# A change to a kernel

A Trainium2 kernel in raw Bass. Each change is traced through the code before it is run; then its result is given, and at the end why.

## The inputs

From the reference program:

~~~python
kernel_name = 'mk_gnn_preln_d2_gnn_r64_4d40ad'
~~~

The reference program's inputs, by name, type and shape:

~~~text
x: float32 [100000, 64]
src: int32 [25000]
dst: int32 [25000]
edge_attr_8: float32 [25000, 8]
L0_gnn_Wq: float32 [64, 64]
L0_gnn_Wk: float32 [64, 64]
L0_gnn_Wv: float32 [64, 64]
L1_gnn_W1l: float32 [64, 128]
L1_gnn_b1: float32 [128]
L1_gnn_W1r: float32 [64, 128]
L1_gnn_W2l: float32 [128, 64]
L1_gnn_b2: float32 [64]
L1_gnn_W2r: float32 [128, 64]
~~~

## The kernel

This version passes the check below. Parts that the changes do not touch are left out, as marked.

~~~python
import concourse.bass as bass
from concourse import mybir
from contextlib import ExitStack
N, E, D, HEADS, HID = 100000, 25000, 64, 4, 128
HD = D // HEADS
P = 128
COLS = -(-E // P)
TILES = 4
ROUNDS = COLS // TILES
W = D + HEADS
PAD_KEY = N + TILES * P
TABLE = -(-(PAD_KEY + 1) // (ROUNDS * P // 4)) * (ROUNDS * P // 4)
EPS = 1e-5
ROWS = 16
# ... lines 15 to 17 left out
NB = 4
# ... lines 19 to 25 left out
LO = 256
HI = (N - 1) // LO + 1
# ... lines 28 to 32 left out
assert FINDS * FIND_TILES == COLS and FIND_FROM + FINDS <= ROUNDS
R8 = 8
UNIT = P * R8
UNITS = N // UNIT
UTAIL = (N - UNITS * UNIT) // R8
# ... lines 38 to 45 stand in the diff
def gnn_kernel(nc, x, src, dst, Wq, Wk, Wv, W1l, b1, W1r, W2l, b2, W2r, out):
    fp32, bf16, i32 = mybir.dt.float32, mybir.dt.bfloat16, mybir.dt.int32
    ALU, ACT, AX = mybir.AluOpType, mybir.ActivationFunctionType, mybir.AxisListType
    V, A, T = nc.vector, nc.scalar, nc.tensor
    ctx = ExitStack()
    with ctx:
        def sb(name, shape, dt=fp32):
            return ctx.enter_context(nc.sbuf_tensor(name, shape, dt))
        def pb(name, shape, dt=fp32):
            return ctx.enter_context(nc.psum_tensor(name, shape, dt))
        def sem(name):
            return ctx.enter_context(nc.semaphore(name))
        def two(make, name, *shape):
            return [make(f"{name}{n}", *shape) for n in range(2)]
        def ring(make, name, *shape):
            return [make(f"{name}{n}", *shape) for n in range(NB)]
# ... lines 62 to 69 left out
        zeros = work[:, :]
# ... lines 71 to 75 left out
        w2r = sb("w2r", [P, D])
        b1c = sb("b1c", [P, 1])
        b2f = sb("b2f", [3, D])
# ... lines 79 to 81 left out
        b2rows = sb("b2rows", [3, R8, D], bf16)
        ones3 = sb("ones3", [3, P], bf16)
        src_key = sb("src_key", [P, ROUNDS, TILES], i32)
        dst_key = sb("dst_key", [P, ROUNDS, TILES], i32)
        spare = sb("spare", [P, ROUNDS, TILES], i32)
        x_rows = sb("x_rows", [P, ROUNDS, 2 * TILES], i32)
        keys_f = sb("keys_f", [P, 2 * ROUNDS, 2 * TILES])
        dst_row = sb("dst_row", [P, ROUNDS, TILES], i32)
        part_i = sb("part_i", [P, COLS], i32)
        lo_f = sb("lo_f", [P, COLS])
        hi_f = sb("hi_f", [P, COLS])
# ... lines 93 to 98 stand in the diff
        big = sb("big", [P, 2 * ROUNDS * TILES * D])
        free = big[:, 0:ROUNDS * TILES * D]
        edge = big[:, ROUNDS * TILES * D:].rearrange("p (i t d) -> p i t d", t=TILES, d=D)
        slots = big[:].rearrange("p (i w) -> p i w", i=ROUNDS)
        cat_e = big[:].rearrange("p (i t e d) -> p i t e d", i=ROUNDS, t=TILES, e=2)
        at = 0
        x_early = []
        for _n in EARLY:
            x_early.append(free[:, at:at + TILES * 2 * D].rearrange("p (j e d) -> p j e d", e=2, d=D))
            at += TILES * 2 * D
# ... lines 109 to 119 left out
        high_at = at
        high = [free[:, high_at + n * HIST_TILES * (HI + 1) // 2:high_at + (n + 1) * HIST_TILES * (HI + 1) // 2].bitcast(bf16)
                .rearrange("p (t w) -> p t w", t=HIST_TILES) for n in range(2)]
        lo_row = [free[:, high_at + n * FIND_TILES * P // 2:high_at + (n + 1) * FIND_TILES * P // 2].bitcast(bf16) for n in range(2)]
        found = [free[:, high_at + FIND_TILES * P + n * HI:high_at + FIND_TILES * P + (n + 1) * HI] for n in range(2)]
        at += HIST_TILES * (HI + 1)
        count_i = free[:, at:at + HI + 1].bitcast(i32)
        at += HI + 1
        count_f = free[:, at:at + HI + 1]
        at += HI + 1
# ... lines 130 to 136 stand in the diff
        pushed = sb("pushed", [P, TILES])
        sums = ring(sb, "sums", [P, TILES * W])
        sum_row = ring(sb, "sum_row", [P, TILES], i32)
        stats = sb("stats", [P, ROWS, 6])
        mean2 = sb("mean2", [P, ROWS])
        diff = sb("diff", [P, ROWS])
        ssq = sb("ssq", [P, ROWS])
        ssq2 = sb("ssq2", [P, ROWS])
        logv = sb("logv", [P, ROWS])
        rstd = sb("rstd", [P, ROWS])
# ... lines 147 to 150 left out
        gT = two(sb, "gT", [P, 4 * P])
        h_mid, h_pair = (t[:].rearrange("p (j e d) -> p j e d", e=2, d=D) for t in gT)
# ... lines 153 to 158 left out
        vals = two(sb, "vals", [P, TILES, W])
        z_inv = sb("z_inv", [P, TILES, HEADS])
        x1_e = sb("x1_e", [P, TILES, D])
# ... lines 162 to 176 stand in the diff
        HIST, KEYS_T = bank[:, 6:8, :], bank[:, 6, :]
        CATT, G = bank[:, 0:2, :], [bank[:, 2, :], bank[:, 3, :]]
        MSG, LAST_SUMS, Y = bank[:, 4, :], bank[:, 5, :], [bank[:, 6, :], bank[:, 7, :]]
# ... lines 180 to 188 stand in the diff
        hist_copied, hist_split = sem("hist_copied"), sem("hist_split")
        lo_row_in = two(sem, "lo_row_in")
        lowT_ready, find_done, found_read = sem("lowT_ready"), sem("find_done"), sem("found_read")
        key_flat, key_rows_out = sem("keys_flat"), sem("key_rows_stored")
        key_row_in = two(sem, "key_row_in")
        same_done, sum_done = sem("same_done"), sem("sum_done")
        sums_ready, row_ready = sem("sums_ready"), sem("sum_row_ready")
        scattered = sem("scattered")
        waits_met = sem("waits_met")
        got_early = [sem(f"got_x_early{n}") for n in range(len(EARLY))]
        got_x, got_att, got_agg = ring(sem, "got_x"), ring(sem, "got_att"), two(sem, "got_agg")
        agg_here = sem("agg_batches_here")
        ssq_ready, rstd_ready = sem("ssq_ready"), sem("rstd_ready")
        h_ready, hT_done, hT_copied = sem("h_ready"), sem("hT_done"), sem("hT_copied")
        qkv_done, q_copied, att_ready, exp_ready = sem("qkv_done"), sem("q_copied"), sem("att_ready"), sem("exp_ready")
        vals_ready, kept_x, kept_h = sem("vals_ready"), sem("kept_x"), sem("kept_h")
        xm_ready, he_ready = sem("x_centred"), sem("h_edge_ready")
        loaded = [sem(f"chunk_loaded{n}") for n in range(NB)]
        stored = [sem(f"chunk_stored{n}") for n in range(NB)]
        x1_ready = sem("x1_ready")
# ... lines 209 to 219 stand in the diff
        def unit_of(t, u):
            if u == UNITS:
                return t[UNITS * UNIT:N, :].rearrange("(p r) w -> p (r w)", r=R8)
            return t[u * UNIT:(u + 1) * UNIT, :].rearrange("(p r) w -> p (r w)", r=R8)
        def unit_rows(tile, u):
            return tile[0:UTAIL if u == UNITS else P]
        def bcast(col, inner):
            return col.unsqueeze(len(col.shape)).broadcast_to([*col.shape, inner])
# ... lines 228 to 230 left out
            elsewhere = len([e for e in EARLY if e < i and e % NB == i % NB])
            return x_pair[i % NB], got_x[i % NB], (i // NB + 1 - elsewhere) * 128
# ... lines 233 to 245 stand in the diff
        ALL = DIRECT + KEPT + LAST
        SAGE, OUT = ROUNDS, 2 * ROUNDS
        block = ctx.enter_context(nc.Block())
        @block.sync
        def _(sp):
            last = E - (P - 1) * COLS
            for key, given in ((src_key, src), (dst_key, dst)):
                flat = key[:].rearrange("p a b -> p (a b)")
                if key is src_key:
                    sp.wait_ge(s_fill, 2)
                sp.dma_start(flat[0:P - 1, :], given[0:(P - 1) * COLS].rearrange("(p c) -> p c", c=COLS)).then_inc(s_keys, 16)
                sp.dma_start(flat[P - 1:P, 0:last], given[(P - 1) * COLS:E].rearrange("(p c) -> p c", p=1)).then_inc(s_keys, 16)
            sp.wait_ge(s_fill, 3)
# ... lines 259 to 265 stand in the diff
                                  for t in (att_sums, agg_sums))
            with sp.Fori(0, ROUNDS) as c:
                sp.dma_start(att_flat[c], zeros).then_inc(s_z0, 16)
# ... lines 269 to 271 left out
            def load_lo_row(r):
# ... lines 273 to 275 left out
                if r >= 2:
                    sp.wait_ge(lowT_ready, r - 1)
# ... lines 278 to 293 stand in the diff
                sp.dma_start(chunk_rows(xb[c % NB], c), x_chunks[c - 1] if c else x_t).then_inc(loaded[c % NB], 16)
            def load_sums(c):
                sp.dma_start(chunk_rows(tb[c % NB], c), att_chunks[c - 1] if c else att_t).then_inc(loaded[c % NB], 16)
# ... lines 297 to 299 left out
            sp.wait_ge(scattered, 64 * SAGE)
            for c in range(NB - 1):
                load_sums(c)
# ... lines 303 to 322 stand in the diff
                    sp.wait_ge(catT_done, node_group(s - NB, 1) + 1)
                sp.dma_start(unit_rows(cat[s % NB], s)[:, :, 0, :], unit_of(agg_sums, s).rearrange("p (r d) -> p r d", d=D)).then_inc(agg_in[s % NB], 16)
            def load_key_row(i):
                b = OUT + i
                sp.wait_ge(same_done, b - 1)
                sp.dma_start(key_row[b % 2][:], key_row_of(SAGE + i)).then_inc(key_row_in[b % 2], 16)
# ... lines 329 to 400 stand in the diff
            G_.memset(src_key[:], PAD_KEY).then_inc(s_fill, 1)
            G_.memset(dst_key[:], PAD_KEY).then_inc(s_fill, 1)
            G_.memset(wqkv[:], 0.0).then_inc(s_fill, 1)
            G_.memset(zeros, 0.0).then_inc(s_fill, 1)
            G_.memset(ident[:], 0.0).then_inc(s_plain, 1)
            G_.memset(upto[:], 1.0).then_inc(s_plain, 1)
# ... lines 407 to 412 stand in the diff
            G_.affine_select(out=upto[:, (TILES - 1) * P:], in_=upto[:, (TILES - 1) * P:], compare_op=ALU.is_ge, fill=0.0, base=0,
                             pattern=[[-1, P]], channel_multiplier=1).then_inc(s_mask, 1)
            def after_waits():
                pool.sem_inc(waits_met, 1)
            def gather(to, table, row, s):
                pool.indirect_dma_start(out=to, out_offset=None, in_=table,
                                        in_offset=bass.IndirectOffsetOnAxis(ap=row, axis=0)).then_inc(s, 16)
            def scatter(b, table, row_of, values):
                pool.wait_ge(sums_ready, b + 1)
                if b < OUT:
                    pool.wait_ge(row_ready, b + 1)
                if b:
                    pool.wait_ge(scattered, 64 * b)
                after_waits()
                for j in range(TILES):
                    pool.indirect_dma_start(out=table, out_offset=bass.IndirectOffsetOnAxis(ap=row_of(j), axis=0),
                                            in_=values[:, j, :], in_offset=None, compute_op=ALU.add).then_inc(scattered, 16)
# ... lines 430 to 437 left out
            def gather_x(i, those=range(2 * TILES)):
                to, landed, _ = pair_of(i)
# ... lines 440 to 459 left out
            for i in range(LATE + 1, ROUNDS):
                pool.wait_ge(h_ready, i - NB + 1)
                pool.wait_ge(kept_x, i - NB + 1)
                after_waits()
# ... lines 464 to 467 left out
            pool.wait_ge(scattered, 64 * SAGE)
            pool.wait_ge(s_z1, 16 * ROUNDS)
            for i in range(ROUNDS):
                if i >= NB:
                    pool.wait_ge(he_ready, i - NB + 1)
                after_waits()
# ... lines 474 to 484 left out
            pool.wait_ge(scattered, 64 * OUT)
            for b in range(AHEAD):
                for j in range(TILES):
# ... lines 488 to 498 stand in the diff
                    agg_batch_here(b - 1)
                scatter_out(i)
# ... lines 501 to 511 stand in the diff
            def mark(ins):
                nonlocal steps
                ins.then_inc(v_step, 1)
                steps += 1
                return steps
            def link(ins):
                dve.wait_ge(v_step, mark(ins))
            V.memset(eps[:], EPS).then_inc(s_ones, 1)
            V.memset(ones3[:], 1.0).then_inc(s_ones, 1)
# ... lines 521 to 527 stand in the diff
                V.tensor_scalar(x_rows[:, 0:ROUNDS, one], key[:], float(N - 1), None, ALU.min).then_inc(x_rows_ready, 1)
                V.tensor_copy(half[:, :, 0:TILES], key[:])
# ... lines 530 to 535 left out
            link(V.tensor_scalar(part_i[:], flat_key, 8, None, ALU.logical_shift_right))
            V.tensor_copy(lane[:], lane_i[:])
# ... lines 538 to 544 stand in the diff
            link(V.tensor_tensor(b2rest[:, 1, :], b2rest[:, 0, :], b2part[:, 1, :], ALU.subtract))
            link(V.tensor_copy(b2part[:, 2, :], b2rest[:, 1, :]))
            link(V.tensor_scalar(b2sel[:], b2part[:, 0, :], ident[0:3, 0:1], None, ALU.mult))
            for n in (1, 2):
                link(V.scalar_tensor_tensor(out=b2sel[:], in0=b2part[:, n, :], scalar=ident[0:3, n:n + 1], in1=b2sel[:],
                                            op0=ALU.mult, op1=ALU.add))
            V.tensor_copy(b2rows[:], b2sel[:].unsqueeze(1).broadcast_to([3, R8, D])).then_inc(s_b2, 1)
            def compare(b):
# ... lines 553 to 555 left out
                for j in range(TILES):
                    w = (j + 1) * P
                    ins = V.scalar_tensor_tensor(out=same[b % 2][:, pieces(j):pieces(j + 1)], in0=key_row[b % 2][:, 0:w],
                                                 scalar=keys_f[:, b, j:j + 1], in1=upto[:, (TILES - 1 - j) * P:],
                                                 op0=ALU.is_equal, op1=ALU.mult, accum_out=count[:, j:j + 1])
                ins.then_inc(same_done, 1)
            def target(b):
                dve.wait_ge(same_done, b + 1)
                if SAGE > b >= NB:
                    dve.wait_ge(scattered, 64 * (b - NB + 1))
                key = keys_f[:, b, :]
                link(V.scalar_tensor_tensor(out=pushed[:], in0=count[:], scalar=1.0, in1=key[:, TILES:], op0=ALU.is_gt, op1=ALU.mult))
                to = sum_row[b % NB][:] if b < SAGE else dst_row[:, b - SAGE, :]
                V.tensor_tensor(to, pushed[:], key[:, 0:TILES], ALU.add).then_inc(row_ready, 1)
            def deviations(of, n):
                for r in range(n):
                    ins = V.bn_stats(stats[:, r, :], of[:, r, :])
# ... lines 573 to 575 left out
                landed = mark(V.tensor_tensor(diff[:, 0:n], even[:, :, 1], odd[:, :, 1], ALU.subtract))
# ... lines 577 to 595 left out
            def weighted(i):
                dve.wait_ge(exp_ready, i + 1)
                for a in range(2):
                    tiles = slice(2 * a, 2 * a + 2)
                    ins = V.tensor_tensor(by_head(vals[i % 2][:, tiles, 0:D]), by_head(QKV[:, a, :, 2 * D:3 * D]),
                                          bcast(vals[i % 2][:, tiles, D:W], HD), ALU.mult)
                ins.then_inc(vals_ready, 1)
            def low_bytes(i):
                if i >= 2:
                    dve.wait_ge(hist_done, i - 1)
                for t, c in enumerate(hist_tiles(i)):
                    ins = V.tensor_scalar(low[i % 2][:, t, :], count_f[:, 0:LO], lo_f[:, c:c + 1], None, ALU.is_equal)
# ... lines 608 to 613 left out
            def transposed_low(r):
# ... lines 615 to 617 left out
                for h in range(2):
                    ins = V.tensor_scalar(lowT[r % 2][:, h, :], lo_row[r % 2], lane[:, h:h + 1], None, ALU.is_equal)
# ... lines 620 to 660 left out
            for i in range(ROUNDS):
# ... lines 662 to 678 left out
                V.tensor_tensor(xb[n], xb[n], sums_n[:, :, 0:D], ALU.add).then_inc(x1_ready, 1)
# ... lines 680 to 689 left out
            def node_cat(s):
                dve.wait_ge(x1_in[s % NX], 16 * (s // NX + 1))
                dve.wait_ge(rstd_ready, OUT + s)
                statistics(xa[s % NX], R8)
                link(centre(xa[s % NX], mid, R8))
                dve.wait_ge(rstd_ready, OUT + s + 1)
# ... lines 696 to 709 stand in the diff
                dve.wait_ge(sum_done, b - 1)
                for j in range(TILES):
                    ins = V.tensor_scalar(same[b % 2][:, pieces(j):pieces(j + 1)], key_row[b % 2][:, 0:(j + 1) * P],
                                          keys_f[:, SAGE + i, j:j + 1], None, ALU.is_equal)
                ins.then_inc(same_done, 1)
            def message(i):
                dve.wait_ge(w2_done, edge_group(i) + 1)
                if i >= 2:
                    dve.wait_ge(sum_done, OUT + i - 1)
                V.tensor_tensor(msg[i % 2][:], MSG[:, 0:TILES * D].rearrange("p (t d) -> p t d", d=D),
# ... lines 720 to 746 stand in the diff
            def load_key_row(b):
                if b >= 2:
                    act.wait_ge(same_done, b - 1)
                A.dma_start(key_row[b % 2][:], key_row_of(b)).then_inc(key_row_in[b % 2], 16)
            def rsqrt(n, r, bias):
                nonlocal steps
                act.wait_ge(ssq_ready, r + 1)
                A.activation(logv[:, 0:n], ssq[:, 0:n], ACT.Ln, bias=bias, scale=1.0 / D).then_inc(a_step, 1)
                steps += 1
                act.wait_ge(a_step, steps)
                A.activation(rstd[:, 0:n], logv[:, 0:n], ACT.Exp, scale=-0.5).then_inc(rstd_ready, 1)
            def copy_sums(b, of, width):
                act.wait_ge(sum_done, b + 1)
                if b >= NB:
                    act.wait_ge(scattered, 64 * (b - NB + 1))
# ... lines 762 to 768 stand in the diff
            act.wait_ge(a_step, steps)
            for n in range(2):
                A.dma_start(key_dram[n * COLS:n * COLS + P, :], keyT[:, 2 * n, :]).then_inc(key_rows_out, 16)
                A.dma_start(key_dram[n * COLS + P:(n + 1) * COLS, :], keyT[2 * P - COLS:P, 2 * n + 1, :]).then_inc(key_rows_out, 16)
            A.copy(loT, HIST[:, 1, 0:2 * P].rearrange("p (a w) -> p a w", a=2)).then_inc(partsT_copied, 2)
            act.wait_ge(key_rows_out, 64)
            load_key_row(0)
            load_key_row(1)
            def q_and_exp(i):
# ... lines 778 to 780 left out
                A.copy(q_sb[:].rearrange("p (a t) d -> p a t d", a=2), QKV[:, :, :, 0:D]).then_inc(q_copied, 1)
# ... lines 782 to 784 left out
                A.activation(vals[i % 2][:, :, D:W], att_c[:], ACT.Exp).then_inc(exp_ready, 1)
            def high_steps(i):
                if i >= 2:
                    act.wait_ge(hist_done, i - 1)
                for t, c in enumerate(hist_tiles(i)):
                    ins = A.activation(high[i % 2][:, t, :], count_f, ACT.Sign, bias=hi_half[:, c:c + 1], scale=-1.0)
                ins.then_inc(high_ready, 1)
# ... lines 792 to 811 left out
            for i in range(ROUNDS):
# ... lines 813 to 818 left out
                for j in range(TILES):
                    ins = A.activation(h_e[i % 2][:, j, :], x_mid[i % 2][:, j, :], ACT.Relu, scale=rstd[:, TILES + j:TILES + j + 1])
                ins.then_inc(he_ready, 1)
                if i + 2 < ROUNDS:
                    load_key_row(b + 2)
                for j in range(TILES):
                    ins = A.activation(cat_e[:, i, j, 1, :], x_mid[i % 2][:, j, :], ACT.Relu, scale=rstd[:, j:j + 1])
                ins.then_inc(kept_h, 1)
                copy_sums(b, SUMS[b % 2], D)
            def hidden(g):
                act.wait_ge(g_done, g + 1)
                if g >= 2:
                    act.wait_ge(w2_done, g - 1)
                A.activation(gT[g % 2][:], G[g % 2], ACT.Relu, bias=b1c[:, 0:1]).then_inc(g_ready, 1)
            def group(g):
                act.wait_ge(catT_done, g + 1)
                if g >= 2:
                    act.wait_ge(g_done, g - 1)
                A.copy(catT[g % 2][:], CATT[:, g % 2, :]).then_inc(catT_copied, 1)
                if g:
# ... lines 839 to 873 stand in the diff
            def sum_up(b, to, values, width):
                pe.wait_ge(same_done, b + 1)
                for i in range(TILES):
                    for j in range(i, TILES):
# ... lines 878 to 886 stand in the diff
                    T.transpose(KEYS_T[:, (2 * m + n) * P:(2 * m + n + 1) * P], keys[:].rearrange("p i t -> p (i t)")[:, first:first + P], ident[:])
            pe.wait_ge(parts_ready, 1)
            for n, first in enumerate((0, COLS - P)):
                ins = T.transpose(HIST[:, 1, n * P:(n + 1) * P], lo_f[:, first:first + P], ident[:])
            ins.then_inc(partsT, 1)
# ... lines 892 to 897 left out
            def build_hist(i):
                pe.wait_ge(low_ready, i + 1)
                pe.wait_ge(high_ready, i + 1)
                for t, c in enumerate(hist_tiles(i)):
                    for h in range(2):
                        ins = T.matmul(HIST[:, h, 0:HI + 1], low[i % 2][:, t, h * P:(h + 1) * P], high[i % 2][:, t, :],
                                       start=(c == 0), stop=(c == COLS - 1))
                ins.then_inc(hist_done, 1)
            def find(r):
# ... lines 907 to 909 left out
                for t in range(FIND_TILES):
# ... lines 911 to 913 left out
                    for h in range(2):
                        one = lowT[r % 2][:, h, t * P:(t + 1) * P]
                        T.matmul(HIST[:, c % 2, 0:HI], one, hist_hi[:, h, :], start=(h == 0), stop=False)
                        ins = T.matmul(HIST[:, c % 2, 0:HI], one, hist_lo[:, h, :], start=False, stop=(h == 1))
                    ins.then_inc(find_done, 1)
            for i in range(ROUNDS):
# ... lines 920 to 926 left out
                for j in range(TILES):
                    ins = T.transpose(HT[:, j * P:(j + 1) * P], h_pair[:, j].rearrange("p e d -> p (e d)"), ident[:])
# ... lines 929 to 932 left out
                for j in range(TILES):
                    ins = T.matmul(QKV[:, j // 2, j % 2, :], hT[:, j * P:(j + 1) * P], wqkv[:], start=True, stop=True)
# ... lines 935 to 941 left out
            pe.wait_ge(sums_ready, OUT)
            pe.wait_ge(found_read, COLS)
            pe.wait_ge(s_b2, 1)
            def transposes(g, of):
                if g >= 2:
                    pe.wait_ge(catT_copied, g - 1)
                for t in range(4):
                    ins = T.transpose(CATT[:, g % 2, t * P:(t + 1) * P], of(t), ident[:])
                ins.then_inc(catT_done, 1)
            def node_transposes(s, q):
                if q == 0:
                    pe.wait_ge(cat_ready, s + 1)
                    pe.wait_ge(agg_in[s % NB], 16 * (s // NB + 1))
                transposes(node_group(s, q), lambda t: cat[s % NB][:, 4 * q + t].rearrange("p e d -> p (e d)"))
            def edge_transposes(i):
                pe.wait_ge(agg_here, i + 1)
                pe.wait_ge(kept_h, i + 1)
                transposes(edge_group(i), lambda t: cat_e[:, i, t].rearrange("p e d -> p (e d)"))
            def times_w1(g):
                pe.wait_ge(catT_copied, g + 1)
                if g >= 2:
                    pe.wait_ge(g_ready, g - 1)
                T.matmul(G[g % 2], w1[:], catT[g % 2][:], start=True, stop=True).then_inc(g_done, 1)
            def node_w2(s, q):
# ... lines 966 to 983 stand in the diff
                pe.wait_ge(g_ready, g + 1)
                if i:
                    pe.wait_ge(msg_ready, i)
                for t in range(TILES):
                    ins = T.matmul(MSG[:, t * D:(t + 1) * D], gT[g % 2][:, t * P:(t + 1) * P], w2l[:], start=True, stop=True)
                ins.then_inc(w2_done, 1)
            def sum_messages(i):
# ... lines 991 to 1036 stand in the diff
    import numpy as np
    import concourse.bacc as bacc
    from concourse.bass_utils import run_bass_kernel_spmd
# ... lines 1040 to 1045 left out
    out = nc.dram_tensor("out", (TABLE, D), mybir.dt.float32, kind="ExternalOutput").ap()
# ... lines 1047 to 1049 left out
~~~

## The check

Each version is built for the chip and then run in the instruction-level simulator with its race detector on. The run must end, and the outputs must be finite and agree with the reference within bounds. A version can fail by a data race, a semaphore race, a deadlock, NaN or inf, wrong values, a read of memory that it has not written, or a refusal by the build. The simulator fills memory that was never written with NaN and refuses most reads of bytes that still belong to an earlier tile. The race detector takes semaphore waits and drains, with what follows from them, as order. Queue order serves between TensorE's matmuls and transposes, except in the row-tile case below; on another engine it does not order a compute instruction's write after an earlier compute instruction's read, whatever the distance. It also counts as data races, when nothing orders them, two engines on one PSUM bank and 32-partition quadrant, reads included; two matmuls from different row tiles of one tiling mode into one bank and quadrant; and two Pool instructions in which different Q7 cores both read or both write the same 16 partitions, the cores being counted from each operand's start partition. A wait on an engine's compute instruction covers its earlier compute instructions. Most reads of SBUF or PSUM bytes last written under another tensor's name are refused, padding included.

## Change 1, to the kernel above

~~~diff
--- before.py
+++ after.py
@@ -38,8 +38,10 @@
 DIRECT = 24
 KEPT = ROUNDS
 LAST = UNITS + 1 - DIRECT - KEPT
-NX = 6
+NX = 12
+X_AHEAD = 8
 AHEAD = 30
+EDGE_FROM = DIRECT - 3
 assert UNITS * UNIT + UTAIL * R8 == N
 def pieces(j):
     return j * (j + 1) // 2 * P
@@ -93,6 +95,7 @@
         hi_half = sb("hi_half", [P, COLS])
         lane_i = sb("lane_i", [P, 2], i32)
         lane = sb("lane", [P, 2])
+        unit_row = sb("unit_row", [P, UNITS + 1], i32)
         cnt = sb("cnt", [P, ROUNDS, TILES])
         cnt_sq = sb("cnt_sq", [P, ROUNDS, TILES])
         cnt_inv = sb("cnt_inv", [P, ROUNDS, TILES])
@@ -130,7 +133,11 @@
         keyT = free[:, at:at + 4 * P].rearrange("p (a w) -> p a w", a=4)
         at += 4 * P
         loT = free[:, at:at + P].bitcast(bf16).rearrange("p (a w) -> p a w", a=2)
-        assert at + P <= ROUNDS * TILES * D
+        at += P
+        b2w = free[:, at:at + D]
+        at += D
+        b2all = free[:, at:at + R8 * D]
+        assert at + R8 * D <= ROUNDS * TILES * D
         key_row = two(sb, "key_row", [P, TILES * P])
         same = two(sb, "same", [P, pieces(TILES)])
         count = sb("count", [P, TILES])
@@ -162,15 +169,13 @@
         h_e = two(sb, "h_e", [P, TILES, D])
         msg = h_e
         zn = sb("zn", [P, ROWS, HEADS])
-        area = sb("area", [P, (NX + 2 * NB + NB + 3) * R8 * D])
-        assert NB * ROWS * (D + W) <= (NX + 2 * NB + NB + 3) * R8 * D
+        area = sb("area", [P, (NX + 2 * NB) * R8 * D])
+        assert NB * ROWS * (D + W) <= (NX + 2 * NB) * R8 * D
         xb = [area[:, n * ROWS * D:(n + 1) * ROWS * D].rearrange("p (r d) -> p r d", d=D) for n in range(NB)]
         tb = [area[:, NB * ROWS * D + n * ROWS * W:NB * ROWS * D + (n + 1) * ROWS * W].rearrange("p (r w) -> p r w", w=W) for n in range(NB)]
         HALF = R8 * D
         xa = [area[:, n * HALF:(n + 1) * HALF].rearrange("p (r d) -> p r d", d=D) for n in range(NX)]
         cat = [area[:, (NX + 2 * n) * HALF:(NX + 2 * n + 2) * HALF].rearrange("p (r e d) -> p r e d", e=2, d=D) for n in range(NB)]
-        total_k = [area[:, (NX + 2 * NB + n) * HALF:(NX + 2 * NB + n + 1) * HALF] for n in range(NB)]
-        total_l = [area[:, (NX + 3 * NB + n) * HALF:(NX + 3 * NB + n + 1) * HALF].rearrange("p (r d) -> p r d", d=D) for n in range(3)]
         bank = pb("bank", [P, 8, 512])
         HT, SUMS = bank[:, 1, :], [bank[:, 4, :], bank[:, 5, :]]
         QKV = bank[:, 2:4, 0:6 * D].rearrange("p a (t w) -> p a t w", t=2)
@@ -180,9 +185,9 @@
         s_w, s_keys = sem("weights_in"), sem("edges_in")
         s_fill, s_mask, s_ones = sem("filled"), sem("masks_made"), sem("constants_set")
         s_plain = sem("masks_filled")
-        s_z0, s_z1, s_zo = sem("att_sums_zeroed"), sem("agg_sums_zeroed"), sem("spare_rows_zeroed")
+        s_z0, s_z1, s_out = sem("att_sums_zeroed"), sem("agg_sums_zeroed"), sem("out_begun")
         x_rows_ready = sem("x_rows_ready")
-        s_b2 = sem("b2_ready")
+        s_b2, s_b2all = sem("b2_ready"), sem("b2_repeated")
         v_step, a_step = sem("vector_step"), sem("scalar_step")
         parts_ready, partsT, partsT_copied, parts_out = sem("parts_ready"), sem("partsT_done"), sem("partsT_copied"), sem("parts_stored")
         low_ready, high_ready, hist_done = sem("low_ready"), sem("high_ready"), sem("hist_done")
@@ -209,11 +214,10 @@
         x1_in = [sem(f"x1_in{n}") for n in range(NX)]
         agg_in = ring(sem, "agg_in")
         direct_out = [sem(f"direct_stored{n}") for n in range(NX)]
-        cat_ready, y_read, y_kept, msg_ready = sem("cat_ready"), sem("y_read"), sem("y_kept"), sem("messages_ready")
+        cat_ready, y_read, msg_ready = sem("cat_ready"), sem("y_read"), sem("messages_ready")
         catT_done, catT_copied, g_done, g_ready, w2_done = sem("catT_done"), sem("catT_copied"), sem("g_done"), sem("g_ready"), sem("w2_done")
-        totals_in, last_in = ring(sem, "kept_totals_in"), [sem(f"last_totals_in{n}") for n in range(3)]
-        merged = sem("kept_merged")
-        kept_out, last_out = ring(sem, "kept_stored"), [sem(f"last_stored{n}") for n in range(3)]
+        kept_out = sem("kept_added")
+        last_out = [sem(f"last_added{n}") for n in range(NX)]
         def chunk_of(t):
             return t[0:FULL * CHUNK, :].rearrange("(c p r) w -> c p (r w)", p=P, r=ROWS), \
                 t[FULL * CHUNK:N, :].rearrange("(p r) w -> p (r w)", r=ROWS)
@@ -233,13 +237,11 @@
         def hist_tiles(i):
             return range(HIST_TILES * i, min(HIST_TILES * (i + 1), COLS))
         def node_group(s, q):
-            if s < DIRECT:
-                return 2 * s + q
-            if s < DIRECT + KEPT:
-                return 2 * DIRECT + 3 * (s - DIRECT) + q
-            return 2 * DIRECT + 3 * KEPT + 2 * (s - DIRECT - KEPT) + q
-        def edge_group(i):
-            return 2 * DIRECT + 3 * i + 2
+            return 2 * s + min(max(s - EDGE_FROM, 0), ROUNDS) + q
+        def edge_group(e):
+            return 2 * (EDGE_FROM + e) + e + 2
+        def edges_beside(s):
+            return s - EDGE_FROM if 0 <= s - EDGE_FROM < ROUNDS else None
         def key_row_of(b):
             flat = key_dram.rearrange("c p -> (c p)")[b * TILES * P:(b + 1) * TILES * P]
             return flat.rearrange("(a n) -> a n", a=1).broadcast_to([P, TILES * P])
@@ -259,7 +261,8 @@
             for to, of in ((wqkv[0:D, 0:D], Wq), (wqkv[D:P, D:2 * D], Wk), (wqkv[D:P, 2 * D:3 * D], Wv),
                            (w1[0:D, :], W1l), (w1[D:P, :], W1r), (w2l[:, :], W2l), (w2r[:, :], W2r),
                            (b1c[:, :], b1.rearrange("(p a) -> p a", a=1)),
-                           (b2f[:, :], b2.rearrange("(a n) -> a n", a=1).broadcast_to([3, D]))):
+                           (b2f[:, :], b2.rearrange("(a n) -> a n", a=1).broadcast_to([3, D])),
+                           (b2w, b2.rearrange("(a n) -> a n", a=1).broadcast_to([P, D]))):
                 sp.dma_start(to, of).then_inc(s_w, 16)
             sp.wait_ge(s_fill, 4)
             att_flat, agg_flat = (t.rearrange("n w -> (n w)").rearrange("(c p f) -> c p f", c=ROUNDS, p=P)
@@ -278,16 +281,21 @@
                 w = FIND_TILES * P
                 row = lo_dram.rearrange("c p -> (c p)")[r * w:(r + 1) * w].rearrange("(a n) -> a n", a=1)
                 sp.dma_start(lo_row[r % 2], row.broadcast_to([P, w])).then_inc(lo_row_in[r % 2], 16)
+            sp.dma_start(out[N:TABLE, :].rearrange("(p r) w -> p (r w)", p=P), zeros[:, 0:(TABLE - N) * D // P]).then_inc(s_out, 16)
+            sp.wait_ge(s_b2all, 1)
+            begun = DIRECT
             for c in range(ROUNDS):
                 sp.wait_ge(h_ready, min(c, ROUNDS - LEAD) + 1)
                 sp.dma_start(agg_flat[c], zeros[:, 0:ZA]).then_inc(s_z1, 16)
                 if 0 <= c - FIND_FROM + 1 < FINDS:
                     load_lo_row(c - FIND_FROM + 1)
-            sp.dma_start(out[N:TABLE, :].rearrange("(p r) w -> p (r w)", p=P), zeros[:, 0:(TABLE - N) * D // P]).then_inc(s_zo, 16)
+                for u in range(begun, min(DIRECT + (UNITS + 1 - DIRECT) * (c + 1) // ROUNDS, UNITS + 1)):
+                    sp.dma_start(unit_of(out, u), unit_rows(b2all, u)).then_inc(s_out, 16)
+                    begun = u + 1
+            assert begun == UNITS + 1
             x_chunks, x_t = chunk_of(x)
             att_chunks, att_t = chunk_of(att_sums)
             x1_chunks, x1_t = chunk_of(x1_dram)
-            out_chunks, out_t = chunk_of(out)
             def chunk_rows(tile, c):
                 return tile[0:P if c else TAIL].rearrange("p r w -> p (r w)")
             def load_x(c):
@@ -303,20 +311,21 @@
             for c in range(ROUNDS):
                 if c + NB - 1 < ROUNDS:
                     if c:
-                        sp.wait_ge(stored[(c - 1) % NB], ((c - 1) // NB + 1) * 32)
+                        sp.wait_ge(stored[(c - 1) % NB], ((c - 1) // NB + 1) * 16)
                     load_x(c + NB - 1)
                     load_sums(c + NB - 1)
                 sp.wait_ge(x1_ready, c + 1)
                 sp.dma_start(x1_chunks[c - 1] if c else x1_t, chunk_rows(xb[c % NB], c)).then_inc(stored[c % NB], 16)
-                sp.dma_start(out_chunks[c - 1] if c else out_t, chunk_rows(xb[c % NB], c)).then_inc(stored[c % NB], 16)
             for n in range(NB):
-                sp.wait_ge(stored[n], 32 * len(range(n, ROUNDS, NB)))
+                sp.wait_ge(stored[n], 16 * len(range(n, ROUNDS, NB)))
             def load_x1(s):
                 if s >= NX:
                     if s - NX < DIRECT:
                         sp.wait_ge(direct_out[s % NX], 16 * (s // NX))
+                    elif s - NX < DIRECT + KEPT:
+                        sp.wait_ge(y_read, s - NX + 1)
                     else:
-                        sp.wait_ge(cat_ready, s - NX + 1)
+                        sp.wait_ge(last_out[s % NX], 16 * ((s - NX - DIRECT - KEPT) // NX + 1))
                 sp.dma_start(unit_rows(xa[s % NX], s).rearrange("p r d -> p (r d)"), unit_of(x1_dram, s)).then_inc(x1_in[s % NX], 16)
             def load_agg(s):
                 if s >= NB:
@@ -329,72 +338,28 @@
             def store_direct(s):
                 sp.wait_ge(y_read, s + 1)
                 sp.dma_start(unit_of(out, s), xa[s % NX].rearrange("p r d -> p (r d)")).then_inc(direct_out[s % NX], 16)
-            for s in range(4):
+            for s in range(X_AHEAD):
                 load_x1(s)
             sp.wait_ge(scattered, 64 * OUT)
             for s in range(3):
                 load_agg(s)
             sp.wait_ge(same_done, OUT)
-            for i in range(2):
-                load_key_row(i)
-            for s in range(DIRECT):
-                if s:
+            for e in range(2):
+                load_key_row(e)
+            for s in range(ALL):
+                if 1 <= s <= DIRECT:
                     store_direct(s - 1)
-                load_agg(s + 3)
-                load_x1(s + 4)
-            for i in range(KEPT):
-                s = DIRECT + i
-                if i == 0:
-                    store_direct(s - 1)
-                load_agg(s + 3)
-                load_x1(s + 4)
-                if i + 2 < KEPT:
-                    load_key_row(i + 2)
-            def load_kept_total(t):
-                if t >= NB:
-                    sp.wait_ge(kept_out[t % NB], 16 * (t // NB))
-                sp.dma_start(total_k[t % NB], unit_of(out, DIRECT + t)).then_inc(totals_in[t % NB], 16)
-            def load_last_total(f):
-                if f >= 3:
-                    sp.wait_ge(last_out[f % 3], 16 * (f // 3))
-                s = DIRECT + KEPT + f
-                sp.dma_start(unit_rows(total_l[f % 3], s).rearrange("p r d -> p (r d)"), unit_of(out, s)).then_inc(last_in[f % 3], 16)
-            def store_kept(t):
-                sp.wait_ge(merged, t + 1)
-                sp.dma_start(unit_of(out, DIRECT + t), total_k[t % NB]).then_inc(kept_out[t % NB], 16)
-            def store_last(f):
-                s = DIRECT + KEPT + f
-                sp.wait_ge(y_read, DIRECT + f + 1)
-                sp.dma_start(unit_of(out, s), unit_rows(total_l[f % 3], s).rearrange("p r d -> p (r d)")).then_inc(last_out[f % 3], 16)
-            for f in range(LAST):
-                s = DIRECT + KEPT + f
                 if s + 3 < ALL:
                     load_agg(s + 3)
-                if s + 4 < ALL:
-                    load_x1(s + 4)
-                if f == 0:
-                    sp.wait_ge(scattered, 3 * 64 * ROUNDS)
-                    load_last_total(0)
-                    for t in range(NB):
-                        load_kept_total(t)
-                    load_last_total(1)
-                else:
-                    store_last(f - 1)
-                    if f + 1 < LAST:
-                        load_last_total(f + 1)
-                    for t in (2 * f - 2, 2 * f - 1):
-                        store_kept(t)
-                    for t in (2 * f, 2 * f + 1):
-                        if NB <= t + 2 < KEPT:
-                            load_kept_total(t + 2)
-            store_last(LAST - 1)
-            for t in range(2 * LAST - 2, KEPT):
-                store_kept(t)
-            for n in range(NB):
-                sp.wait_ge(kept_out[n], 16 * len(range(n, KEPT, NB)))
-            for n in range(3):
-                sp.wait_ge(last_out[n], 16 * len(range(n, LAST, 3)))
-            sp.wait_ge(s_zo, 16)
+                e = edges_beside(s)
+                if e is not None and e + 2 < ROUNDS:
+                    load_key_row(e + 2)
+                if s + X_AHEAD < ALL:
+                    load_x1(s + X_AHEAD)
+            sp.wait_ge(kept_out, 16 * KEPT)
+            for n in range(NX):
+                sp.wait_ge(last_out[n], 16 * len([s for s in range(DIRECT + KEPT, ALL) if s % NX == n]))
+            sp.wait_ge(s_out, 16 * (UNITS + 2 - DIRECT))
         @block.gpsimd
         def _(pool):
             G_ = nc.gpsimd
@@ -407,6 +372,7 @@
             G_.iota(spare[:], pattern=[[0, ROUNDS], [P, TILES]], base=N, channel_multiplier=1).then_inc(s_mask, 1)
             G_.iota(count_i, pattern=[[1, HI + 1]], base=0, channel_multiplier=0).then_inc(s_mask, 1)
             G_.iota(lane_i[:], pattern=[[P, 2]], base=0, channel_multiplier=1).then_inc(s_mask, 1)
+            G_.iota(unit_row[:], pattern=[[P, UNITS + 1]], base=0, channel_multiplier=1).then_inc(s_mask, 1)
             pool.wait_ge(s_plain, 2)
             G_.affine_select(out=ident[:], in_=ident[:], compare_op=ALU.not_equal, fill=1.0, base=0,
                              pattern=[[-1, P]], channel_multiplier=1).then_inc(s_mask, 1)
@@ -488,11 +454,9 @@
                     gather_agg(b, j)
                 if b:
                     agg_batch_here(b - 1)
-            for n in range(NB):
-                pool.wait_ge(stored[n], 32 * len(range(n, ROUNDS, NB)))
             for n in range(NX):
                 pool.wait_ge(direct_out[n], 16 * len(range(n, DIRECT, NX)))
-            pool.wait_ge(s_zo, 16)
+            pool.wait_ge(s_out, 16 * (UNITS + 2 - DIRECT))
             for i in range(ROUNDS):
                 b = AHEAD + i // 2
                 if i % 2 and b - 1 < ROUNDS:
@@ -501,11 +465,19 @@
                 if b < ROUNDS:
                     for j in (0, 1) if i % 2 == 0 else (2, 3):
                         gather_agg(b, j)
-            for t in range(KEPT):
-                pool.wait_ge(totals_in[t % NB], 16 * (t // NB + 1))
-                if t == 0:
-                    pool.wait_ge(y_kept, KEPT)
-                G_.tensor_tensor(total_k[t % NB], total_k[t % NB], slots[:, t, :], ALU.add).then_inc(merged, 1)
+            out8 = out.rearrange("(n r) w -> n (r w)", r=R8)
+            def add(u, of, s):
+                pool.indirect_dma_start(out=out8, out_offset=bass.IndirectOffsetOnAxis(ap=unit_row[:, u:u + 1], axis=0),
+                                        in_=of, in_offset=None, compute_op=ALU.add).then_inc(s, 16)
+            pool.wait_ge(s_mask, 6)
+            pool.wait_ge(scattered, 64 * (OUT + ROUNDS))
+            for f in range(LAST):
+                s = DIRECT + KEPT + f
+                pool.wait_ge(y_read, s + 1)
+                after_waits()
+                add(s, xa[s % NX].rearrange("p r d -> p (r d)"), last_out[s % NX])
+                for t in range(2 * f, min(2 * f + 2, KEPT)):
+                    add(DIRECT + t, slots[:, t, :], kept_out)
         @block.vector
         def _(dve):
             steps = 0
@@ -521,7 +493,7 @@
             V.memset(xb[0], 0.0).then_inc(s_ones, 1)
             V.memset(tb[0], 0.0).then_inc(s_ones, 1)
             dve.wait_ge(s_keys, 64)
-            dve.wait_ge(s_mask, 5)
+            dve.wait_ge(s_mask, 6)
             for n, key in enumerate((src_key, dst_key)):
                 one = slice(n * TILES, (n + 1) * TILES)
                 half = keys_f[:, n * ROUNDS:(n + 1) * ROUNDS]
@@ -538,7 +510,8 @@
             V.tensor_copy(count_f, count_i)
             link(V.tensor_copy(hi_f[:], part_i[:]))
             V.tensor_scalar(hi_half[:], hi_f[:], 0.5, None, ALU.add).then_inc(parts_ready, 1)
-            dve.wait_ge(s_w, 16 * 9)
+            dve.wait_ge(s_w, 16 * 10)
+            V.tensor_copy(b2all.rearrange("p (r d) -> p r d", d=D), b2w.unsqueeze(1).broadcast_to([P, R8, D])).then_inc(s_b2all, 1)
             link(V.tensor_copy(b2part[:, 0, :], b2f[:]))
             link(V.tensor_tensor(b2rest[:, 0, :], b2f[:], b2part[:, 0, :], ALU.subtract))
             link(V.tensor_copy(b2part[:, 1, :], b2rest[:, 0, :]))
@@ -696,14 +669,11 @@
                 if s >= NB:
                     dve.wait_ge(catT_done, node_group(s - NB, 1) + 1)
                 scaled(mid, cat[s % NB][:, :, 1, :], R8).then_inc(cat_ready, 1)
-            def output(s, to):
+            def output(s):
                 dve.wait_ge(w2_done, node_group(s, 1) + 1)
-                V.tensor_tensor(to, to, Y[s % 2].rearrange("p (r d) -> p r d", d=D), ALU.add).then_inc(y_read, 1)
-            def output_direct(s):
-                output(s, xa[s % NX])
-            def output_last(f):
-                dve.wait_ge(last_in[f % 3], 16 * (f // 3 + 1))
-                output(DIRECT + KEPT + f, total_l[f % 3])
+                own = xa[s % NX]
+                to = slots[:, s - DIRECT, :].rearrange("p (r d) -> p r d", d=D) if DIRECT <= s < DIRECT + KEPT else own
+                V.tensor_tensor(to, own, Y[s % 2].rearrange("p (r d) -> p r d", d=D), ALU.add).then_inc(y_read, 1)
             def equal(i):
                 b = OUT + i
                 dve.wait_ge(key_row_in[b % 2], 16 * (b // 2 + 1))
@@ -720,27 +690,19 @@
                                 bcast(cnt_inv[:, i, :], D), ALU.mult).then_inc(msg_ready, 1)
             dve.wait_ge(sum_done, OUT)
             dve.wait_ge(s_z1, 16 * ROUNDS)
-            dve.wait_ge(s_zo, 16)
+            dve.wait_ge(s_out, 16 * (UNITS + 2 - DIRECT))
             node_cat(0)
-            for s in range(DIRECT):
-                node_cat(s + 1)
+            for s in range(ALL):
+                if s + 1 < ALL:
+                    node_cat(s + 1)
                 if s:
-                    output_direct(s - 1)
-            for i in range(KEPT):
-                node_cat(DIRECT + i + 1)
-                if i:
-                    message(i - 1)
-                else:
-                    output_direct(DIRECT - 1)
-                equal(i)
-            for f in range(LAST):
-                if f == 0:
-                    message(KEPT - 1)
-                if f + 1 < LAST:
-                    node_cat(DIRECT + KEPT + f + 1)
-                if f:
-                    output_last(f - 1)
-            output_last(LAST - 1)
+                    output(s - 1)
+                e = s - EDGE_FROM
+                if 0 < e <= ROUNDS:
+                    message(e - 1)
+                if 0 <= e < ROUNDS:
+                    equal(e)
+            output(ALL - 1)
         @block.scalar
         def _(act):
             steps = 0
@@ -762,7 +724,7 @@
                 A.copy(sums[b % NB][:, 0:TILES * width], of[:, 0:TILES * width]).then_inc(sums_ready, 1)
             A.preload_act_table_set("natural_log_exp_and_others")
             act.wait_ge(s_ones, 4)
-            act.wait_ge(s_w, 16 * 9)
+            act.wait_ge(s_w, 16 * 10)
             act.wait_ge(partsT, 1)
             A.copy(keyT, KEYS_T.rearrange("p (a w) -> p a w", a=4)).then_inc(a_step, 1)
             steps += 1
@@ -839,35 +801,17 @@
                     hidden(g - 1)
             def node_rsqrt(s):
                 rsqrt(R8, OUT + s, eps[:, 0:1])
-            def keep(i):
-                s = DIRECT + i
-                act.wait_ge(w2_done, node_group(s, 1) + 1)
-                A.copy(slots[:, i, :], Y[s % 2]).then_inc(y_kept, 1)
             node_rsqrt(0)
-            for s in range(DIRECT):
+            for s in range(ALL):
                 group(node_group(s, 0))
-                node_rsqrt(s + 1)
-                group(node_group(s, 1))
-            for i in range(KEPT):
-                s = DIRECT + i
-                group(node_group(s, 0))
-                if i >= 2:
-                    copy_sums(OUT + i - 2, LAST_SUMS, D)
-                node_rsqrt(s + 1)
-                group(node_group(s, 1))
-                if i:
-                    keep(i - 1)
-                group(edge_group(i))
-            for f in range(LAST):
-                s = DIRECT + KEPT + f
-                group(node_group(s, 0))
-                if f < 2:
-                    copy_sums(OUT + KEPT - 2 + f, LAST_SUMS, D)
-                if f + 1 < LAST:
+                e = s - EDGE_FROM
+                if 0 <= e - 2 < ROUNDS:
+                    copy_sums(OUT + e - 2, LAST_SUMS, D)
+                if s + 1 < ALL:
                     node_rsqrt(s + 1)
                 group(node_group(s, 1))
-                if f == 0:
-                    keep(KEPT - 1)
+                if 0 <= e < ROUNDS:
+                    group(edge_group(e))
             hidden(node_group(ALL - 1, 1))
         @block.tensor
         def _(pe):
@@ -878,9 +822,9 @@
                         ins = T.matmul(to[:, i * width:(i + 1) * width], same[b % 2][:, pieces(j) + i * P:pieces(j) + (i + 1) * P],
                                        values[:, j, :], start=(j == i), stop=(j == TILES - 1))
                 ins.then_inc(sum_done, 1)
-            pe.wait_ge(s_mask, 5)
+            pe.wait_ge(s_mask, 6)
             pe.wait_ge(s_ones, 4)
-            pe.wait_ge(s_w, 16 * 9)
+            pe.wait_ge(s_w, 16 * 10)
             pe.wait_ge(key_flat, 1)
             for n, first in enumerate((0, COLS - P)):
                 for m, keys in enumerate((cnt_inv, cnt_sq)):
@@ -966,18 +910,15 @@
                 g = node_group(s, q)
                 pe.wait_ge(g_ready, g + 1)
                 to = Y[s % 2]
-                if q == 0:
-                    before = s - 2
-                    if 0 <= before < DIRECT:
-                        pe.wait_ge(y_read, before + 1)
-                    elif DIRECT <= before < DIRECT + KEPT:
-                        pe.wait_ge(y_kept, before - DIRECT + 1)
-                    elif before >= 0:
-                        pe.wait_ge(y_read, before - KEPT + 1)
+                if q == 0 and s >= 2:
+                    pe.wait_ge(y_read, s - 1)
+                direct = s < DIRECT
+                if q == 0 and direct:
                     T.matmul(to, ones3[:], b2rows[:].rearrange("p a d -> p (a d)"), start=True, stop=False)
                 for t in range(4):
                     o = (q * 4 + t) * D
-                    ins = T.matmul(to[:, o:o + D], gT[g % 2][:, t * P:(t + 1) * P], w2r[:], start=False, stop=(q == 1 and t == 3))
+                    ins = T.matmul(to[:, o:o + D], gT[g % 2][:, t * P:(t + 1) * P], w2r[:], start=not direct,
+                                   stop=not direct or (q == 1 and t == 3))
                 ins.then_inc(w2_done, 1)
             def edge_w2(i):
                 g = edge_group(i)
@@ -991,46 +932,29 @@
                 pe.wait_ge(msg_ready, i + 1)
                 pe.wait_ge(sums_ready, OUT + i)
                 sum_up(OUT + i, LAST_SUMS, msg[i % 2], D)
-            for s in range(DIRECT):
-                node_transposes(s, 0)
-                if s:
-                    times_w1(node_group(s - 1, 1))
-                    node_w2(s - 1, 0)
-                node_transposes(s, 1)
-                times_w1(node_group(s, 0))
-                if s:
-                    node_w2(s - 1, 1)
-            for i in range(KEPT):
-                s = DIRECT + i
-                node_transposes(s, 0)
-                times_w1(node_group(s, 0) - 1)
-                node_w2(s - 1, 1 if i else 0)
-                node_transposes(s, 1)
-                times_w1(node_group(s, 0))
-                if i:
-                    edge_w2(i - 1)
-                else:
-                    node_w2(s - 1, 1)
-                edge_transposes(i)
-                times_w1(node_group(s, 1))
-                node_w2(s, 0)
-                if i:
-                    sum_messages(i - 1)
-            for f in range(LAST):
-                s = DIRECT + KEPT + f
-                node_transposes(s, 0)
-                times_w1(node_group(s, 0) - 1)
-                node_w2(s - 1, 0 if f else 1)
-                node_transposes(s, 1)
-                times_w1(node_group(s, 0))
-                if f:
-                    node_w2(s - 1, 1)
-                else:
-                    edge_w2(KEPT - 1)
-                    sum_messages(KEPT - 1)
+            def second_layer(g):
+                for s in range(ALL):
+                    if g in (node_group(s, 0), node_group(s, 1)):
+                        return node_w2(s, g - node_group(s, 0))
+                edge_w2(next(e for e in range(ROUNDS) if edge_group(e) == g))
+            def layers_behind(g):
+                if g >= 1:
+                    times_w1(g - 1)
+                if g >= 2:
+                    second_layer(g - 2)
+            for s in range(ALL):
+                for q in range(2):
+                    node_transposes(s, q)
+                    layers_behind(node_group(s, q))
+                e = s - EDGE_FROM
+                if 0 <= e < ROUNDS:
+                    edge_transposes(e)
+                    layers_behind(edge_group(e))
+                if 0 < e <= ROUNDS:
+                    sum_messages(e - 1)
             times_w1(node_group(ALL - 1, 1))
-            node_w2(ALL - 1, 0)
-            node_w2(ALL - 1, 1)
+            second_layer(node_group(ALL - 1, 0))
+            second_layer(node_group(ALL - 1, 1))
 _INS = ["x", "src", "dst", "L0_gnn_Wq", "L0_gnn_Wk", "L0_gnn_Wv", "L1_gnn_W1l", "L1_gnn_b1", "L1_gnn_W1r",
         "L1_gnn_W2l", "L1_gnn_b2", "L1_gnn_W2r"]
 def kernel(**inputs):
~~~

### Trace

1. The hunks, in order.
   - Constants: NX 6 to 12, X_AHEAD=8, EDGE_FROM=21.
   - New `unit_row` [P, 98] i32; `b2w` (64 columns) and `b2all` (512 columns) in `free`.
   - `area` becomes 20 halves; `total_k` and `total_l` go.
   - Semaphores: `s_zo` becomes `s_out`, `s_b2all` is new, `y_kept`, `totals_in`, `last_in` and `merged` go, and `kept_out`/`last_out` are reshaped.
   - New group numbering.
   - SP: a b2 load, spare rows zeroed earlier, 74 unit stores of `b2all` into `out`, one `stored` DMA per chunk, and one merged node loop.
   - Pool: iota for `unit_row`, a wait on `s_out`, and indirect adds in place of the merge.
   - DVE: fills `b2all`; `output` writes `slots` or `xa`.
   - ACT, PE: merged loops; b2 matmul only for direct units.

2. Constants. COLS=196, ROUNDS=49, UNITS=97, UTAIL=84, so ALL=98, KEPT=49, LAST=25. `area` is 20*512=10240 columns against the asserted 8448, and shrinks by 512 columns. `unit_row` adds 392 bytes. Semaphores grow by 10 net, and their full total cannot be formed from the printed lines. `s_w` goes from 9 to 10 loads and all waits follow. `s_mask` gains one iota, and DVE, PE and Pool wait for 6.

3. `s_out` count. The spare-row store gives 1. The loop bound is 24+74*(c+1)//49: c=0 stores unit 24 (bound 25), c=24 reaches 24+37=61, and c=48 reaches 98. That is 74 stores, 75 in all, and UNITS+2-DIRECT=75. The waits are exact.

4. Indirect add bounds. TABLE=65*1568=101920, so `out8` has 12740 rows of 512 elements. `unit_row[p,u]`=p+128u reaches 12543, inside. For u=97, partitions 84 to 127 address rows from 12500 up, which are spare rows past N. Their source in `xa[1]` is stale but was written under the same tensor `area`. Rows are unique within one DMA. Earlier scatters are closed by `pool.wait_ge(scattered, 64 * (OUT + ROUNDS))`, and initial stores by the `s_out` wait.

5. Slots of `xa`. `load_x1(97)` waits `last_out[1]` for 16*((85-73)//12+1)=32, the adds of units 73 and 85: right. A kept slot waits `y_read` at s-11, after DVE has read it; the result went to `slots`. Direct slots wait 16*(s//12), and `store_direct(s-1)` precedes. The first 12 slots overlay `xb`/`tb`, closed by the `stored` waits after `x1_ready`.

6. Groups. s=21 gives 42, 43; edge 0 is 44; s=22 gives 45, 46; edge 1 is 47. s=69 gives 186, 187; edge 48 is 188; s=70 gives 189. No gap. PE runs layer 1 one group behind and layer 2 two behind, ACT `group` follows the same order. `y_read >= s-1` protects Y[s%2].

7. Could the merged loops deadlock? SP at s=77 waits the add of unit 73, which needs all scatters. The last messages are summed on PE at s=70 and copied on ACT at s=71; x1 is loaded to 84 and agg to 80 by then. Pool's first final scatter needs direct store 23, issued at SP s=24, while ACT first needs that scatter at `copy_sums(OUT+4)`, s=27. `agg_batch_here(29+k)` follows scatter 2k, and 2k is below 29+k-2 for k up to 19. No cycle is seen.

8. PSUM. For kept and last units each matmul has `start=True` on disjoint 64-column pieces of one bank. Per the Trainium skill's page "PSUM — Partial Sum Buffer", `first_mm` clears bits and not data, so finished pieces keep their values. b2 comes from the initial `out`, so it is added once.

9. `slots[:, s-24]` is written by `output(s)`. It overlays `cat_e[:, s-24]`, whose PE reading, `edge_transposes(s-24)`, ran at s-3, before the `w2_done` that DVE waits for. Closed.

10. `b2all`. Writer: DVE tensor_copy, then `s_b2all`; SP waits for it before the stores. Readers: 74 DMAs, `sp.dma_start(unit_of(out, u), unit_rows(b2all, u)).then_inc(s_out, 16)`, one after another through c=48. Where do the bytes lie? `free = big[:, 0:12544]`, and `b2all` is 512 columns inside it. `cat_e` views all of `big`, 512 columns per i, so `b2all` lies under one or two of the batches i=0 to 24, in both the e=0 and e=1 halves.

11. Who writes those columns next? In the second edge pass ACT runs `A.activation(cat_e[:, i, j, 1, :], ...)` for every i, and Pool afterwards gathers into the e=0 half for b below AHEAD=30. Are these after the `b2all` reads? Each store's completion reaches only `s_out`. That name is new, so every wait on it is in the diff: Pool before the final scatter, after the AHEAD gathers; DVE before `node_cat(0)`; SP at the end. ACT has none, and all three come after the ACT writes of the second pass.

12. Could another wait imply it? `pool.wait_ge(s_z1, 16 * ROUNDS)` covers the agg zero stores, which are other DMAs; at c=48 the unit stores even follow the last of them. `scattered` at 64*SAGE and the chunk `stored` waits concern other DMAs too. Issuing later DMAs from SP does not help: the Trainium skill's page "DMA: Bandwidth & Descriptors" says completion is not FIFO per issuing engine, and the order a kernel has is the completion semaphore. The left-out lines cannot wait on a semaphore that did not exist in them. So DMA reads of `b2all` and ACT's writes to the same SBUF bytes are unordered, and so are Pool's gathers into them.

13. In practice the stores probably finish long before the second pass, so values would likely be right, but the detector takes only semaphore order. The earlier version had no such reader: its early `out` store read `zeros`, in `work`, and the old `out` chunk stores read `xb`.

14. Weighing. Counts, indices, groups and PSUM use all hold. The one fault is the missing order between the `b2all` stores and the reuse of `big` as `cat_e`. It does not depend on schedule, and it is met first at ACT's `cat_e` write in the second edge pass. A data race is the forecast; the remaining doubt is whether the detector orders DMAs of one queue in some further way.

Verdict before the run: it fails with a data race (chance of passing: 20 in 100).

### Result

The version passed the check. It also gave the right result on a Trainium2 chip.

## Why change 1 passed

A near version failed with a data race:

~~~text
RaceCondition: Single-core race (core 0)
WRITE(area) without proper synchronization with prior op READ(area) that updates last_added1 to 32, but this WRITE only waited on last_added1 >= 16. Both are SDMA packets (numbered per (queue, engine) ring, over the whole run, in the order their producers registered them): prior is packets on SWDGE queue 0 (qPoolDynamic) engines 0,1,2,3,4,5,6,7,8,9,10,11,12,13,14,15 (#1408 on engine 0); current is packets on HWDGE queue of SP (qSPDynamicHW) engines 0,1,2,3,4,5,6,7,8,9,10,11,12,13 (#627 on engine 0): different DMA queues, and nothing but a waited semaphore orders packets across queues. Remedy:  [cut]
[cut]
~~~

From that version to this one:

~~~diff
--- before.py
+++ after.py
@@ -326,5 +326,5 @@
                         sp.wait_ge(y_read, s - NX + 1)
                     else:
-                        sp.wait_ge(last_out[s % NX], 16)
+                        sp.wait_ge(last_out[s % NX], 16 * ((s - NX - DIRECT - KEPT) // NX + 1))
                 sp.dma_start(unit_rows(xa[s % NX], s).rearrange("p r d -> p (r d)"), unit_of(x1_dram, s)).then_inc(x1_in[s % NX], 16)
             def load_agg(s):
~~~

The riskiest edit on this evidence is reusing an `xa` slot for x1 while the new indirect add still reads it. `load_x1(97)` overwrites slot 97 % 12 = 1. Among the last units loaded before it, 73 and 85 used that slot, and each add raises `last_out[1]` by 16. The wait `16 * ((s - NX - DIRECT - KEPT) // NX + 1)` gives 16 * ((85 - 73) // 12 + 1) = 32, so unit 85's add has finished. For s = 85 to 96 it gives 16.

The near version waited for 16 always, which unit 73's add alone meets. Its message names that pair: READ(area) raising `last_added1` to 32, and an SP write that waited for only 16. The write's engines 0 to 13 fit unit 97's 84 partitions, since the Trainium skill's page "DMA: Bandwidth & Descriptors" takes the largest divisor up to 16, here 14. The add is on Pool's queue and the load on SP's, so by message and page only a waited semaphore orders them.

The `b2all` reads are likely closed otherwise. Later 128-partition DMAs on SP's queue, such as the chunk loads, use all 16 engines. That page says a completed later descriptor on one engine and queue means earlier ones have finished reading. Which of those waits precedes each `cat_e` write stands in lines left out. The pass and the chip run agree.

The trace in hindsight. Step 12 went wrong, and steps 13 and 14 rest on it. Step 11 had looked only for waits on `s_out`; step 12 then named waits on other DMAs and dismissed them, quoting that completion is not FIFO per issuing engine. That rule concerns engines which a later DMA does not use. The hazard was a write after a DMA's read, and the same page says earlier descriptors on one engine and queue have finished reading once a later one completes. The printed code shows such later SP DMAs after the `b2all` stores: `load_sums(c)` and `load_x(c + NB - 1)`, where every chunk but the first fills 128 partitions. They carry `loaded`, and DVE's use of them leads to `x1_ready` inside its loop over ROUNDS.

Step 13 is right that the detector takes semaphore order, but what follows from a wait on a later DMA belongs to that order, so a direct wait on `s_out` was not the only way to close the reads. Step 10 rightly placed `b2all` under one or two of the batches 0 to 24; which ones depends on omitted lines. Step 5 computed the deciding 32 correctly, as the near run confirms.

To carry over. When a buffer read by DMA is reused, check whether a waited later DMA of the same queue covers all its engines, which closes the reads. When the reader and the overwriting DMA are on different queues, recount the semaphore value for the last use of the slot.
